# A change to a kernel

A Trainium2 kernel in raw Bass. Each change is traced through the code before it is run; then its result is given, and at the end why.

## The inputs

From the reference program:

~~~python
kernel_name = 'mk_adaln_d2_jaxref_r8_2ca892'
~~~

The reference program's inputs, by name, type and shape:

~~~text
L0_attn_x: float32 [2, 2048, 128]
L0_attn_Wq: float32 [128, 128]
L0_attn_Wk: float32 [128, 128]
L0_attn_Wv: float32 [128, 128]
L0_attn_Wo: float32 [128, 128]
L0_attn_alpha_raw: float32 [1, 16, 1, 1]
L0_attn_beta_raw: float32 [1, 16, 1, 1]
L0_ffn_Wqkv: float32 [6, 128, 3072]
L0_ffn_q_scale: float32 [6, 64]
L0_ffn_k_scale: float32 [6, 64]
L0_ffn_Wo: float32 [6, 1024, 128]
L0_ffn_ln_g: float32 [6, 128]
L0_ffn_ln_b: float32 [6, 128]
L0_ffn_W1: float32 [6, 128, 682]
L0_ffn_b1: float32 [6, 682]
L0_ffn_W2: float32 [6, 341, 128]
L0_ffn_b2: float32 [6, 128]
L0_c: float32 [2, 128]
L0_wmod: float32 [128, 768]
L1_attn_ln1_w: float32 [128]
L1_attn_ln1_b: float32 [128]
L1_attn_q_w: float32 [64, 128]
L1_attn_q_b: float32 [64]
L1_attn_k_w: float32 [64, 128]
L1_attn_k_b: float32 [64]
L1_attn_v_w: float32 [128, 128]
L1_attn_v_b: float32 [128]
L1_attn_o_w: float32 [128, 128]
L1_attn_o_b: float32 [128]
L1_attn_ln2_w: float32 [128]
L1_attn_ln2_b: float32 [128]
L1_attn_f1_w: float32 [512, 128]
L1_attn_f1_b: float32 [512]
L1_attn_f2_w: float32 [128, 512]
L1_attn_f2_b: float32 [128]
L1_ffn_wqkv: float32 [2, 128, 1536]
L1_ffn_q_scale: float32 [2, 64]
L1_ffn_k_scale: float32 [2, 64]
L1_ffn_wo: float32 [2, 512, 128]
L1_ffn_ln_g: float32 [2, 128]
L1_ffn_ln_b: float32 [2, 128]
L1_ffn_w1: float32 [2, 128, 682]
L1_ffn_b1: float32 [2, 682]
L1_ffn_w2: float32 [2, 341, 128]
L1_ffn_b2: float32 [2, 128]
L1_c: float32 [2, 128]
L1_wmod: float32 [128, 768]
~~~

## The kernel

This version passes the check below. Parts that the changes do not touch are left out, as marked.

~~~python
from contextlib import ExitStack, contextmanager
from dataclasses import dataclass
import numpy as np
import concourse.bass as bass
from concourse import mybir
from concourse.bass import ds
F32, BF16, I32 = mybir.dt.float32, mybir.dt.bfloat16, mybir.dt.int32
ACT = mybir.ActivationFunctionType
ALU = mybir.AluOpType
AX = mybir.AxisListType
LN_EPS = 1e-5
TILES = 32
ROWS = 2 * 2049
class Steps:
    def __init__(self, eng, sem):
        self.eng, self.sem, self.base, self.n = eng, sem, 0, 0
    def __call__(self, ins, settle=True):
        self.n += 1
        ins.then_inc(self.sem, 1)
        if settle:
            self.eng.wait_ge(self.sem, self.base + self.n)
        return self.base + self.n
    def settle(self):
        self.eng.wait_ge(self.sem, self.base + self.n)
    def turn(self, before, i, per):
        self.base, self.n = before + i * per, 0
@contextmanager
def stage_semaphores(nc, prefix):
    taken = []
    def take(name):
        taken.append(nc.alloc_semaphore(name=f"{prefix}_{name}"))
        return taken[-1]
    yield take
    nc.clear_and_free_semaphores(taken)
    nc.all_engine_barrier()
def wait(eng, sem, value):
    if not isinstance(value, int) or value > 0:
        eng.wait_ge(sem, value)
# ... lines 39 to 44 left out
def inverse_root(step, nc, out, x, half, tmp, newtons=3):
    step(nc.vector.tensor_scalar(out.bitcast(I32), x.bitcast(I32), -0.5, 1597463007.0, ALU.mult, ALU.add))
    step(nc.vector.tensor_scalar(half, x, -0.5, None, ALU.mult))
    for _ in range(newtons):
        step(nc.vector.tensor_tensor(tmp, out, out, ALU.mult))
        step(nc.vector.tensor_tensor(tmp, tmp, half, ALU.mult))
        step(nc.vector.scalar_tensor_tensor(out, tmp, 1.5, out, ALU.add, ALU.mult))
def group_stats(nc, dve, step, x, mean, rstd, bufs):
    st, mv, var, half, tmp = bufs
    for g in range(8):
# ... lines 55 to 59 left out
        step(nc.vector.tensor_scalar(var[:, 4 * g:4 * g + 4], mv[:, :, 1], LN_EPS, None, ALU.add))
    inverse_root(step, nc, rstd[:, :], var[:, :], half[:, :], tmp[:, :])
def modulated_group(nc, step, x, mean, rstd, out, mods, g, layer, part, done):
    for j in range(4):
        T = 4 * g + j
        step(nc.vector.tensor_scalar(out[:, j, :], x[:, T, :], mean[:, T:T + 1], rstd[:, T:T + 1], ALU.subtract, ALU.mult), settle=(j == 3))
    k = g // 4 + 2 * layer
# ... lines 67 to 124 stand in the diff
        keep = lambda n, shape, dt=F32: ctx.enter_context(nc.sbuf_tensor(f"da_{n}", shape, dt))
        mem = keep("mem", [128, 64, 128])
        ident = keep("ident", [128, 128])
        block01 = keep("block01", [128, 16])
        trans_a = keep("trans_a", [128, DH, N_SUB])
# ... lines 130 to 136 stand in the diff
            h = sb("h", [128, 2, 4, 128])
            w3 = sb("w3", [128, 384])
            qs = sb("qs", [128, SUB, 128])
            ks = sb("ks", [128, SUB, 128])
            vs = sb("vs", [128, SUB, H, DH + 1])
            state = sb("state", [128, 2, DH, 128])
# ... lines 143 to 148 stand in the diff
            ones_set = sem("ones_set")
            state_init, factors = sem("state_init"), sem("factors")
            multiplied, summed, outer, updated = ([sem(f"{n}_{part}") for part in ("decay", "write")] for n in ("multiplied", "summed", "outer", "updated"))
            k_forget = hT[:, :].rearrange("p (t d) -> p t d", t=SUB)
            def over_rows(k):
                return k.rearrange("p (h e o) -> p e h o", e=DH, o=1).to_broadcast([128, DH, H, DH])
            def blocks(a):
                return a.rearrange("p e (h r) -> p e h r", r=DH)
# ... lines 157 to 170 stand in the diff
                    sp.wait_ge(ones_set, 1)
                    sp.dma_start(qkv_dram[2].rearrange("(s t) d -> s t d", t=SUB), vs[:, :, :, :].rearrange("s t h e -> s t (h e)")).then_inc(stored, 16)
                    sp.wait_ge(stored, 32)
                    sp.wait_ge(k_normed, 1)
                    sp.dma_start(qkv_dram[1].rearrange("(s t) d -> s t d", t=SUB), ks[:, :, :]).then_inc(stored, 16)
# ... lines 176 to 182 stand in the diff
                        for i in range(4):
                            last = nc.tensor.transpose(ps[g % 2][:, 128 * i:128 * i + 128], h[:, g % 2, i, :], ident[:, :])
                        last.then_inc(hT_ps, 1)
                    pe.wait_ge(hT_done, 8)
                    for t in range(SUB):
                        wait(pe, q_out, t - 3)
                        wait(pe, v_out, t - 3)
                        nc.tensor.matmul(ps[2 + t % 4][:, 0:384], hT[:, t:4096:SUB], w3[:, :], start=True, stop=True).then_inc(proj_ps, 1)
                    for t in range(SUB):
                        for part in range(2):
                            pe.wait_ge(multiplied[part], t + 1)
                            for e in range(DH):
                                last = nc.tensor.matmul(ps[2 + part][:, 0:128], ident[:, :], prod[:, part, e, :], start=(e == 0), stop=(part == 0 and e == DH - 1))
                            if part == 1:
                                last = nc.tensor.matmul(ps[3][:, 0:128].rearrange("p (h d) -> p h d", d=DH), ident[:, :], vs[:, t, :, 0:DH], start=False, stop=True)
                            last.then_inc(summed[part], 1)
                    pe.wait_ge(state_done, 1)
                    pe.wait_ge(v_out, SUB)
                    for j in range(4):
                        wait(pe, tr_done, 2 * (j - 1))
                        for i in range(4):
                            n = 4 * j + i
                            last = nc.tensor.transpose(ps[j % 2][:, 128 * i:128 * i + 128], (state[:, 0, n, :] if n < DH else prod[:, 1, n - DH, :]), ident[:, :])
# ... lines 206 to 212 stand in the diff
                        act.wait_ge(hT_ps, g + 1)
                        nc.scalar.activation(hT[:, 512 * g:512 * g + 512], ps[g % 2][:, :], ACT.Copy).then_inc(hT_done, 1)
                    for t in range(SUB):
                        act.wait_ge(proj_ps, t + 1)
                        nc.scalar.activation(qs[:, t, :], ps[2 + t % 4][:, 0:128], ACT.Copy).then_inc(q_out, 1)
                        nc.scalar.activation(ks[:, t, :], ps[2 + t % 4][:, 128:256], ACT.Copy).then_inc(k_out, 1)
                        nc.scalar.activation(vs[:, t, :, 0:DH], ps[2 + t % 4][:, 256:384].rearrange("p (h e) -> p h e", e=DH), ACT.Copy).then_inc(v_out, 1)
                    for j in range(4):
                        act.wait_ge(tr_ps, j + 1)
                        dst = (trans_a if j < 2 else trans_b)[:, 4 * (j % 2):4 * (j % 2) + 4, :]
                        nc.scalar.activation(dst, ps[j % 2][:, :].rearrange("p (i s) -> p i s", i=4), ACT.Copy).then_inc(tr_done, 2)
                @block.gpsimd
                def _(pool):
                    nc.gpsimd.memset(vs[:, :, :, DH:DH + 1], 1.0).then_inc(ones_set, 1)
# ... lines 227 to 234 stand in the diff
                    dve.wait_ge(sig_exp, 2)
                    for v, f in ((alpha, -0.5), (beta, 2.0)):
# ... lines 237 to 246 stand in the diff
                    step(nc.vector.tensor_scalar(rk_x[:, :], rk_x[:, :], 1e-24, None, ALU.max))
                    inverse_root(step, nc, rk[:, :], rk_x[:, :], rk_half[:, :], rk_tmp[:, :])
                    kg = kf.rearrange("p (g e) -> p g e", e=DH)
                    rkg = rk[:, :].rearrange("p (g o) -> p g o", o=1).to_broadcast([128, SUB * H, DH])
                    nc.vector.tensor_tensor(kg, kg, rkg, ALU.mult).then_inc(k_normed, 1)
                    dve.wait_ge(k_normed, 1)
                    dve.wait_ge(v_out, SUB)
                    dve.wait_ge(stored, 32)
                    vb = vs[:, :, :, 0:DH]
                    per_head = lambda a: a[:, :].rearrange("p (o h u) -> p o h u", o=1, u=1).to_broadcast([128, SUB, H, DH])
                    nc.vector.tensor_tensor(vb, vb, per_head(beta), ALU.mult).then_inc(factors, 1)
                    nc.vector.tensor_tensor(k_forget.rearrange("p t (h e) -> p t h e", e=DH), ks[:, :, :].rearrange("p t (h e) -> p t h e", e=DH), per_head(alpha), ALU.mult).then_inc(factors, 1)
                    step(nc.vector.memset(state[:, :, :, :], 0.0))
                    for e in range(DH):
                        nc.vector.memset(blocks(state[:, 0, :, :])[:, e, :, e], 1.0).then_inc(state_init, 1)
                    dve.wait_ge(state_init, DH)
                    dve.wait_ge(factors, 2)
                    def multiply(part, t):
                        wait(dve, updated[part], t)
                        nc.vector.tensor_tensor(blocks(prod[:, part, :, :]), blocks(state[:, part, :, :]), over_rows(k_forget[:, t, :]), ALU.mult).then_inc(multiplied[part], 1)
                    def update(part, t):
                        dve.wait_ge(summed[part], t + 1)
                        u = ps[2 + part][:, 0:128].rearrange("p (o h r) -> p o h r", o=1, r=DH).to_broadcast([128, DH, H, DH])
                        nc.vector.tensor_tensor(blocks(prod[:, part, :, :]), u, over_rows(ks[:, t, :]), ALU.mult).then_inc(outer[part], 1)
                        dve.wait_ge(outer[part], t + 1)
                        nc.vector.tensor_tensor(state[:, part, :, :], state[:, part, :, :], prod[:, part, :, :], ALU.add).then_inc(updated[part], 1)
                    multiply(0, 0)
                    for t in range(SUB):
                        multiply(1, t)
                        update(0, t)
                        if t + 1 < SUB:
                            multiply(0, t + 1)
                        update(1, t)
                    for part in range(2):
                        dve.wait_ge(updated[part], SUB)
                    step(nc.vector.tensor_copy(prod[:, 1, :, :].rearrange("p d (h e) -> p e h d", e=DH), blocks(state[:, 1, :, :])))
                    dve.sem_inc(state_done, 1)
        with ExitStack() as c3:
            sb = lambda n, shape, dt=F32: c3.enter_context(nc.sbuf_tensor(f"da_{n}", shape, dt))
            ps = [c3.enter_context(nc.psum_tensor(f"da_psb{i}", [128, 512], F32)) for i in range(4)]
# ... lines 287 to 290 left out
            m_init, a_built, m_ps, m_done, wide, wide_ps, mem_done, seq = (sem("c_" + n) for n in ("m_init", "a_built", "m_ps", "m_done", "wide", "wide_ps", "mem_done", "seq"))
            with nc.Block() as block:
                @block.gpsimd
                def _(pool):
                    def emit(s, par):
                        wait(pool, m_ps, 2 * (s - 1))
                        for b in range(2):
                            src = trans_a[:, :, ds(64 * b + s, 1)].rearrange("p e (o n) -> p (n o) e", o=1).to_broadcast([128, 16, DH])
                            nc.gpsimd.tensor_tensor(a_bd[:, par, b, :].rearrange("p (h e) -> p h e", e=DH), src,
                                                    block01[:, :].rearrange("p (h o) -> p h o", o=1).to_broadcast([128, 16, DH]), ALU.mult).then_inc(a_built, 1)
                    pairs(pool, 64, emit)
                @block.tensor
                def _(pe):
                    pe.wait_ge(m_init, 1)
                    def emit(s, par):
                        for b in range(2):
                            pe.wait_ge(a_built, 2 * s + b + 1)
                            wait(pe, m_done, 2 * (s - 1) + b + 1)
                            nc.tensor.matmul(ps[b][:, 0:DH], a_bd[:, par, b, :], mT[:, b, ds(s, 1), :].rearrange("p o d -> p (o d)"),
                                             start=True, stop=True).then_inc(m_ps, 1)
                    pairs(pe, 64, emit)
                    for n in range(16):
                        pe.wait_ge(wide, n + 1)
                        wait(pe, mem_done, n - 1)
                        for i in range(4):
                            last = nc.tensor.transpose(ps[2 + n % 2][:, 128 * i:128 * i + 128], m_bd[:, n % 2, i, :], ident[:, :])
                        last.then_inc(wide_ps, 1)
                @block.scalar
                def _(act):
                    for n in range(16):
                        act.wait_ge(wide_ps, n + 1)
                        nc.scalar.activation(mem[:, 4 * n:4 * n + 4, :], ps[2 + n % 2][:, :].rearrange("p (i c) -> p i c", i=4), ACT.Copy).then_inc(mem_done, 1)
                @block.vector
                def _(dve):
                    step = Steps(dve, seq)
                    step(nc.vector.tensor_scalar(tenth[:, :], block01[:, :], 0.1, None, ALU.mult))
                    nc.vector.memset(mT[:, :, 0:1, :], 0.0).then_inc(m_init, 1)
                    def emit(s, par):
                        for b in range(2):
                            dve.wait_ge(m_ps, 2 * s + b + 1)
                            nc.vector.tensor_tensor(mT[:, b, ds(s + 1, 1), :].rearrange("p o d -> p (o d)"), ps[b][:, 0:DH],
                                                    trans_b[:, :, ds(64 * b + s, 1)].rearrange("p d n -> p (d n)"), ALU.add).then_inc(m_done, 1)
                    pairs(dve, 64, emit)
                    dve.wait_ge(m_done, 128)
                    dve.wait_ge(m_init, 1)
                    for n in range(16):
                        wait(dve, wide_ps, n - 1)
                        for i in range(4):
                            c = 4 * n + i
                            src = mT[:, c // 32, 2 * (c % 32), :]
                            last = nc.vector.tensor_tensor(m_bd[:, n % 2, i, :].rearrange("p (h d) -> p h d", d=DH),
                                                           src.rearrange("p (o d) -> p o d", o=1).to_broadcast([128, 16, DH]),
                                                           tenth[:, :].rearrange("p (h o) -> p h o", o=1).to_broadcast([128, 16, DH]), ALU.mult)
                        last.then_inc(wide, 1)
        with ExitStack() as c4:
# ... lines 346 to 362 left out
            S = {n: sem("t_" + n) for n in (
# ... lines 364 to 389 left out
            with nc.Block() as block:
                @block.sync
                def _(sp):
                    sp.dma_start(w_o[:, :], w_oT).then_inc(S["const"], 16)
                    sp.dma_start(causal[:, :], tables["causal64"]).then_inc(S["const"], 16)
                    sp.dma_start(ident_bf[:, :], tables["ident_bf"]).then_inc(S["const"], 16)
                    for i in range(-1, TILES + LAST):
                        t = i + 1
                        if live(t):
                            wait(sp, S["padded"], count(t - 2))
                            wait(sp, S["attq_ps"], count(t - 2))
                            sp.dma_start(q_in[:, t % 2, :], qkv_dram[0][t * 128:t * 128 + 128, :]).then_inc(qk_loaded[t % 2], 16)
                            sp.dma_start(k_in[:, t % 2, :], qkv_dram[1][t * 128:t * 128 + 128, :]).then_inc(qk_loaded[t % 2], 16)
                        t = i - 2
                        if live(t):
                            wait(sp, S["o_done"], count(t - 2))
                            for half_ in range(2):
                                sp.dma_start(v_in[64 * half_:64 * half_ + 64, t % 2, :, :],
                                             qkv_dram[2][t * 128:t * 128 + 128, :].rearrange("(c k) d -> k c d", c=2)).then_inc(v_loaded[t % 2], 16)
                @block.gpsimd
                def _(pool):
                    pool.wait_ge(S["zeroed"], 2)
                    for i in range(TILES + 2):
                        t = i
                        if live(t):
                            pool.wait_ge(qk_loaded[t % 2], loads(t, 32))
                            wait(pool, S["kT_ps"], count(t - 2))
                            nc.gpsimd.tensor_copy(q_pad[:, t % 2, :, 0:DH], q_in[:, t % 2, :].rearrange("p (h e) -> p h e", e=DH))
                            nc.gpsimd.tensor_copy(k_pad[:, t % 2, :, 0:DH], k_in[:, t % 2, :].rearrange("p (h e) -> p h e", e=DH)).then_inc(S["padded"], 1)
                        t = i - 2
                        if live(t):
                            wait(pool, S["o_done"], count(t - 2))
                            nc.gpsimd.tensor_copy(mem_t[:, t % 2, :, :], mem[:, 2 * t:2 * t + 2, :]).then_inc(S["mem_ready"], 1)
                @block.tensor
                def _(pe):
# ... lines 425 to 490 left out
                    def prob_transposes(i):
                        t = i - 2
                        if live(t):
                            wait(pe, S["kT_done"], count(i))
                            wait(pe, S["pT_done"], count(t - 1, 2))
                            pe.wait_ge(S["exped"], count(t, 2))
# ... lines 497 to 518 left out
                def _(act):
                    def emit(i):
                        if live(i):
                            act.wait_ge(S["qT_ps"], i + 1)
                            wait(act, S["s_done"], i - 1)
                            nc.scalar.activation(q_T[:, i % 2, :], t_ps[0][:, :], ACT.Copy).then_inc(S["qT_done"], 1)
# ... lines 525 to 528 left out
                        nc.scalar.activation(att_q[:, i % 4, a:b], o_ps[:, 0, 256 + a:256 + b], ACT.Copy).then_inc(S["attq_done"], 1)
                        if live(i):
                            act.wait_ge(S["kT_ps"], i + 1)
                            nc.scalar.activation(k_T[:, i % 2, :], t_ps[1][:, :], ACT.Copy).then_inc(S["kT_done"], 1)
                        t = i - 2
                        if live(t):
                            wait(act, S["o_done"], t)
                            for j in range(2):
                                act.wait_ge(S["pT_ps"], 2 * t + j + 1)
                                nc.scalar.activation(p_T[:, j, :, :], t_ps[j][:, :].rearrange("p (h q) -> p h q", h=4), ACT.Copy).then_inc(S["pT_done"], 1)
                        t = i - 1
                        if live(t):
                            for h in range(2):
                                act.wait_ge(S["shifted"], 2 * t + h + 1)
                                ph = p[:, t % 2, 2 * h:2 * h + 2, :, :]
                                nc.scalar.activation(ph, ph, ACT.Exp, scale=float(DH) ** -0.5).then_inc(S["exped"], 1)
# ... lines 545 to 547 left out
                def _(dve):
                    def normalise(i):
                        t = i - 3
                        if live(t):
                            dve.wait_ge(S["o_done"], t + 1)
                            wait(dve, S["scaled"], t)
                            nc.vector.reciprocal(recip[:, :, :].rearrange("x p (j h) -> x j p h", j=2), O_VIEW[:, :, :, :, 8]).then_inc(S["rec_done"], 1)
# ... lines 555 to 569 left out
                    def shift(i):
                        t = i - 1
                        if live(t):
                            dve.wait_ge(S["s_done"], t + 1)
                            wait(dve, S["pT_ps"], 2 * (t - 2) + 2)
                            for h in range(2):
# ... lines 576 to 579 left out
                                wide = neg_max[:, 2 * h:2 * h + 2, :].rearrange("x h (g o) -> x h g o", o=1).to_broadcast([128, 2, 4, 64])
# ... lines 581 to 590 left out
def feed_stage(nc, name, xr, mods, layer, z, x_rows):
    with ExitStack() as ctx:
        sb = lambda n, shape, dt=F32: ctx.enter_context(nc.sbuf_tensor(f"{name}_{n}", shape, dt))
        sem = ctx.enter_context(stage_semaphores(nc, name))
        st, mv = sb("st", [128, 4, 6]), sb("mv", [128, 4, 2])
        mean, var, rstd, half, tmp = (sb(n, [128, 32]) for n in ("mean", "var", "rstd", "half", "tmp"))
        seq, h_ready = sem("seq"), sem("h_ready")
        stored = [sem("stored0"), sem("stored1")]
        with nc.Block() as block:
            @block.vector
            def _(dve):
                step = Steps(dve, seq)
                group_stats(nc, dve, step, xr, mean, rstd, (st, mv, var, half, tmp))
                for g in range(8):
                    modulated_group(nc, step, xr, mean, rstd, z[:, 4 * g:4 * g + 4, :], mods, g, layer, 1, h_ready)
            @block.sync
            def _(sp):
                for g in range(8):
                    sp.wait_ge(h_ready, g + 1)
                    r = 512 * g + g // 4 + 1
                    sp.dma_start(x_rows[r:r + 512, :].rearrange("(t p) d -> p t d", p=128), z[:, 4 * g:4 * g + 4, :]).then_inc(stored[g % 2], 16)
                for j in range(2):
                    sp.wait_ge(stored[j], 64)
def residual_stage(nc, name, xr, mods, k0, z, out=None):
    with ExitStack() as ctx:
        sem = ctx.enter_context(stage_semaphores(nc, name))
        scaled, added, stored = sem("scaled"), sem("added"), sem("stored")
        with nc.Block() as block:
            @block.sync
            def _(sp):
                if out is not None:
                    for g in range(8):
                        sp.wait_ge(added, g + 1)
                        t = 4 * (g % 4)
                        sp.dma_start(out[g // 4].rearrange("(t p) d -> p t d", p=128)[:, t:t + 4, :], xr[:, 4 * g:4 * g + 4, :]).then_inc(stored, 16)
                    sp.wait_ge(stored, 128)
            @block.vector
            def _(dve):
                for g in range(8):
                    k = k0 + g // 4
                    z4 = z[:, 4 * g:4 * g + 4, :]
                    nc.vector.tensor_tensor(z4, z4, mods[:, k:k + 1, 5, :].to_broadcast([128, 4, 128]), ALU.mult).then_inc(scaled, 1)
                for g in range(8):
                    dve.wait_ge(scaled, g + 1)
                    x4 = xr[:, 4 * g:4 * g + 4, :]
                    nc.vector.tensor_tensor(x4, x4, z[:, 4 * g:4 * g + 4, :], ALU.add).then_inc(added, 1)
def linear_block_stage(nc, xr, mods, z, x_rows, W, tables):
    F, NT, NG = 64, TILES, TILES // 4
    with ExitStack() as ctx:
        sb = lambda n, shape, dt=F32: ctx.enter_context(nc.sbuf_tensor(f"la_{n}", shape, dt))
        pb = lambda n, shape=(128, 512): ctx.enter_context(nc.psum_tensor(f"la_{n}", list(shape), F32))
        sem = ctx.enter_context(stage_semaphores(nc, "la"))
# ... lines 643 to 670 left out
        S = {n: sem(n) for n in names}
        pool_steps = sem("pool_steps")
        stored = [sem("stored0"), sem("stored1")]
# ... lines 674 to 688 left out
        with nc.Block() as block:
            @block.sync
            def _(sp):
                for dst, src in loads:
                    sp.dma_start(dst, src).then_inc(S["const"], 16)
                for g in range(NG):
                    sp.wait_ge(S["z_done"], g + 1)
                    r = 512 * g + g // 4 + 1
                    sp.dma_start(x_rows[r:r + 512, :].rearrange("(t p) d -> p t d", p=128), four(z, g)).then_inc(stored[g % 2], 16)
                for j in range(2):
                    sp.wait_ge(stored[j], 16 * NG // 2)
            @block.tensor
            def _(pe):
# ... lines 702 to 790 left out
            def _(act):
# ... lines 792 to 853 left out
            def _(pool):
# ... lines 855 to 883 left out
            def _(dve):
                step = Steps(dve, S["seq"])
# ... lines 886 to 959 left out
def local_block_stage(nc, name, depth, heads, window, x, x_rows, mid_rows, v_rows, weights, tables):
    U = heads // 2
    W = window
# ... lines 963 to 965 left out
    HU = U // 2
# ... lines 967 to 975 left out
    with ExitStack() as ctx:
        sb = lambda n, shape, dt=F32: ctx.enter_context(nc.sbuf_tensor(f"{name}_{n}", shape, dt))
        pb = lambda n, shape=(128, 512), dt=F32: ctx.enter_context(nc.psum_tensor(f"{name}_{n}", list(shape), dt))
        sem = ctx.enter_context(stage_semaphores(nc, name))
# ... lines 980 to 992 left out
        x_in = sb("x_in", [128, 2, 128])
# ... lines 994 to 1035 left out
        S = {n: sem(n) for n in (
            "consts_in", "zeroed",
            "rep_in", "wq_in0", "wq_in1", "wv_in0", "wv_in1", "wo_in", "wf_in", "wd_in", "xin_in0", "xin_in1", "rot_in0", "rot_in1", "fin_in", "mid_stored", "new_stored",
            "v_stored00", "v_stored01", "v_stored10", "v_stored11", "v2_in00", "v2_in01", "v2_in10", "v2_in11", "sp_turn",
            "xT_ps", "proj_ps", "qkT_ps", "v_ps", "score_ps", "pT_ps", "pv_ps", "oT_ps", "y_ps", "fT_ps", "gate_ps", "up_ps", "down_ps",
            "sq_done", "val_done", "xT_done", "qkT_done", "kprev_done", "exp_done", "pT_done", "oT_done", "logs", "root_done",
# ... lines 1042 to 1129 left out
        with nc.Block() as block:
            @block.sync
            def _(sp):
                W_ = weights
# ... lines 1134 to 1155 left out
                def load_scales(k):
# ... lines 1157 to 1160 left out
                    for j, nm in enumerate(("q_scale", "k_scale")):
                        src = W_[nm]
# ... lines 1163 to 1267 left out
            def _(pe):
# ... lines 1269 to 1474 left out
            def _(act):
                nc.scalar.preload_act_table_set("natural_log_exp_and_others")
                def load_projections(k, h):
                    n = 128 * HU
                    src = weights["qkv"][layer_of(k, 0), :, :].rearrange("p (j n) -> p j n", j=3)
# ... lines 1480 to 1501 left out
                def out_copy(k, T, hf):
                    t, h = item(T, hf, AT_OUT)
                    if live(k, t):
                        act.wait_ge(S["oT_ps"], halves(k, t, h))
                        wait(act, S["y_ps"], tiles_(k, t - 1))
                        nc.scalar.activation(outT[:, HU * h:HU * h + HU, :], ps_t[1][:, 0:128 * HU].rearrange("x (u q) -> x u q", u=HU), ACT.Copy).then_inc(S["oT_done"], 1)
                def roots(k, T):
                    t = T - TO_ROOT
                    if live(k, t):
                        act.wait_ge(S["clamped"], tiles_(k, t))
                        wait(act, S["root_done"], tiles_(k, t - 1))
                        nc.scalar.activation(nw_l[:, :], nw_x[:, :], ACT.Ln, scale=2.0).then_inc(S["logs"], 1)
                        act.wait_ge(S["logs"], tiles_(k, t))
                        wait(act, S["normed"], halves(k, t - 2, 1))
                        nc.scalar.activation(rnorm[:, t % 2, :], nw_l[:, :], ACT.Exp, scale=-0.5).then_inc(S["root_done"], 1)
                def val_copy(k, T, hf):
                    t, h = item(T, hf, AT_VAL)
                    if live(k, t):
# ... lines 1520 to 1525 left out
                        src = ps_v[hf][:, 0:128 * HU].rearrange("x (u p d) -> x u p d", u=HU, p=2)
                        v = val[:, tp, h, :, 0:64]
                        dst = v.rearrange("x (p u) d -> x u p d", p=2) if NB == 4 else v.rearrange("x (u p) d -> x u p d", p=2)
                        nc.scalar.activation(dst, src, ACT.Copy).then_inc(S["val_done"], 1)
                def exponentials(k, T, hf):
                    t, h = item(T, hf, AT_SOFTMAX)
                    if live(k, t):
                        act.wait_ge(S["shifted"], halves(k, t, h))
                        nc.scalar.activation(probs[:, h, :], probs[:, h, :], ACT.Exp).then_inc(S["exp_done"], 1)
                def prob_copy(k, T, hf):
                    t, h = item(T, hf, AT_PV)
                    if live(k, t):
                        act.wait_ge(S["pT_ps"], halves(k, t, h))
                        wait(act, S["pv_ps"], halves(k, t, h - 1))
                        nc.scalar.activation(probsT[:, :, :], ps_t[2 - NS][:, :].rearrange("x (i q) -> x i q", i=4), ACT.Copy).then_inc(S["pT_done"], 1)
                def input_copy(k, T):
                    t = T - TO_XT
                    if live(k, t):
# ... lines 1544 to 1546 left out
                        nc.scalar.activation(xT[:, t % 2, :], ps_x[:, 0:128], ACT.Copy).then_inc(S["xT_done"], 1)
                def previous_keys(k, T):
                    t = T - TO_ROOT
                    if live(k, t) and live(k, t - 1):
# ... lines 1551 to 1553 left out
                        nc.scalar.activation(qkT[:, mine, :, 0:W], qkT[:, before, :, 128:128 + W], ACT.Copy, scale=frame[:, 0:1]).then_inc(S["kprev_done"], 1)
                def deviation_roots(k, T):
                    t0 = T - TO_LN
                    if live(k, t0):
# ... lines 1558 to 1560 left out
                        nc.scalar.activation(f_r[:, :], f_l[:, :], ACT.Exp, scale=-0.5).then_inc(S["ln_root"], 1)
# ... lines 1562 to 1569 left out
                def affine(k, T):
                    t0 = T - TO_FT
                    if live(k, t0):
# ... lines 1573 to 1577 left out
                        nc.scalar.activation(f_normT[:, :], ps_x[:, 0:256], ACT.Identity, bias=ln_gb[:, 1:2], scale=ln_gb[:, 0:1]).then_inc(S["fT_done"], 1)
                def gates(k, T):
                    t0 = T - TO_UP
                    if live(k, t0):
                        for c, (c0, cn) in enumerate(CH):
                            act.wait_ge(S["gate_ps"], groups_(k, t0, 2, 1 + c // 2))
                            wait(act, S["hidden_done"], groups_(k, t0 - 2))
                            nc.scalar.activation(gate[0:cn, c, :], ps_gate[c][0:cn, :], ACT.Gelu, bias=b_up[0:cn, 1, c:c + 1], scale=1.0).then_inc(S["gelu_done"], 1)
# ... lines 1586 to 1625 left out
            def _(dve):
# ... lines 1627 to 1635 left out
                def normalise(k, T, hf):
                    t, h = item(T, hf, AT_OUT)
                    if live(k, t):
# ... lines 1639 to 1641 left out
                        nc.vector.reciprocal(sums, O_VIEW[:, :, :, 64]).then_inc(S["rec_done"], 1)
# ... lines 1643 to 1647 left out
                def shift(k, T, hf):
                    t, h = item(T, hf, AT_SOFTMAX)
                    if live(k, t):
# ... lines 1651 to 1657 left out
                        wide = neg_max[:, h, :].rearrange("x (p u o) -> x p u o", p=2, o=1).to_broadcast([128, 2, HU, 2 * W])
                        nc.vector.tensor_tensor(dst, S_VIEW, wide, ALU.add).then_inc(S["shifted"], 1)
                def rotate(k, T, hf, s):
                    t, h = item(T, hf, AT_PROJ)
                    if live(k, t):
# ... lines 1663 to 1672 left out
                        nc.vector.tensor_tensor(R4(sin_part[:, j % 2, :]), qkp[:, :, :, ::-1, :], cs[:, :, 1, :, :, :].to_broadcast([128, 2, 4, 2, 32]), ALU.mult).then_inc(S["rotated"], 1)
                        nc.vector.tensor_reduce(sumsq[:, t % 2, j, :], squares[:, j % 2, :].rearrange("x (g d) -> x g d", g=8), AX.X, ALU.add).then_inc(S["ss_done"], 1)
# ... lines 1675 to 1681 left out
                def add_output(k, T):
                    t = T - TO_OUT
                    if live(k, t):
                        dve.wait_ge(S["y_ps"], tiles_(k, t))
                        x_t = x[:, ds(tile_of(k, t), 1), :].rearrange("p o d -> p (o d)")
                        nc.vector.tensor_tensor(x_t, ps_q[0][:, 0:128], x_t, ALU.add).then_inc(S["mid_done"], 1)
                def deviations(k, T):
                    t0 = T - TO_LN
                    if live(k, t0):
# ... lines 1691 to 1702 left out
                        nc.vector.tensor_tensor(f_x[:, :], f_x[:, :], mean_var[:, :, 1], ALU.add).then_inc(S["var_done"], 1)
# ... lines 1704 to 1719 left out
                def add_group(k, T):
                    t0 = T - TO_DOWN
                    if live(k, t0):
# ... lines 1723 to 1725 left out
                        nc.vector.tensor_tensor(x_g, ps_x[:, 256:512], x_g, ALU.add).then_inc(S["new_done"], 1)
# ... lines 1727 to 1741 left out
            def _(pool):
# ... lines 1743 to 1762 left out
                def add_parts(k, T, hf, s):
                    t, h = item(T, hf, AT_PROJ)
                    if live(k, t):
# ... lines 1766 to 1768 left out
                        nc.gpsimd.tensor_tensor(qk[:, t % 2, h, s, :], cos_part[:, j % 2, :], sin_part[:, j % 2, :], ALU.add).then_inc(S["added"], 1)
# ... lines 1770 to 1778 left out
                def deviation_refine(k, T):
                    t0 = T - TO_LN
                    if live(k, t0):
# ... lines 1782 to 1789 left out
                        nc.gpsimd.tensor_tensor(f_a[:, :], f_a[:, :], three_halves[:, 0:2], ALU.add).then_inc(S["ln_chain"], 1)
# ... lines 1791 to 1807 left out
                bodies(pool, emit)
def two_layer_kernel(nc, t, out):
    dram = lambda n, shape: nc.dram_tensor(n, shape, F32, kind="Internal").ap()
    qkv = [dram(f"l0_{n}", [4096, w]) for n, w in (("q", 128), ("k", 128), ("v", 144))]
    v_rows = [dram(f"v_rows{l}", [2, 2, w + 128, n]) for l, w, n in ((0, 32, 520), (1, 64, 260))]
    x_rows, mid_rows = dram("x_rows", [ROWS, 128]), dram("mid_rows", [ROWS, 128])
    with ExitStack() as ctx:
# ... lines 1815 to 1823 stand in the diff
        local_block_stage(nc, "L0", 6, 16, 32, z, x_rows, mid_rows, v_rows[0], {k: t["L0_ffn_" + v] for k, v in names.items()}, t)
# ... lines 1825 to 1841 stand in the diff
    angle = (np.arange(n, dtype=np.float32)[:, None] * inv[None, :]).astype(np.float32).astype(np.float64)
    base = (half.astype(np.float64) + 0.4 * dim) / (1.4 * dim)
    scale = base[None, :] ** ((np.arange(n) % 128 - 64) / (window // 2))[:, None]
    out = np.zeros((n, 2, 2, dim))
    for a, f in ((0, 8.0 * np.sqrt(2.0) * scale), (1, np.sqrt(2.0) / scale)):
        out[:, a, 0, :] = np.tile(np.cos(angle) * f, 2)
        out[:, a, 1, :] = np.concatenate([-np.sin(angle) * f, np.sin(angle) * f], 1)
    frame = np.tile(base, 4) ** (128 / (window // 2))
    return out.reshape(n, 256).astype(np.float32), frame.reshape(128, 1).astype(np.float32)
def window_masks(window, tiles):
    r, c = np.arange(128)[:, None], np.arange(2 * window)[None, :]
    near = (c >= r % window) & (c <= r % window + window)
    m = np.zeros((tiles, 128, 2 * window), np.float32)
# ... lines 1855 to 1857 left out
def shape_constants():
    p = np.arange(128)
    c = {"ident": np.eye(128, dtype=np.float32), "ident_bf": np.eye(128, dtype=np.float32).astype(mybir.dt.np(BF16)),
         "zeros": np.zeros((16, 128), np.float32), "zero_rows": np.zeros((64, 520), np.float32), "block01": (p[:, None] // 8 == np.arange(16)[None, :]).astype(np.float32),
# ... lines 1862 to 1867 left out
def kernel(**inputs):
# ... lines 1869 to 1872 left out
    arrays = {}
    for name, a in inputs.items():
# ... lines 1875 to 1877 left out
        arrays[name] = np.ascontiguousarray(a)
    arrays.update(shape_constants())
    t = {n: nc.dram_tensor("in_" + n, a.shape, mybir.dt.from_np(a.dtype), kind="ExternalInput").ap() for n, a in arrays.items()}
# ... lines 1881 to 1884 left out
~~~

## The check

Each version is built for the chip and then run in the instruction-level simulator with its race detector on. The run must end, and the outputs must be finite and agree with the reference within bounds. A version can fail by a data race, a semaphore race, a deadlock, NaN or inf, wrong values, a read of memory that it has not written, or a refusal by the build. The simulator fills memory that was never written with NaN and refuses most reads of bytes that still belong to an earlier tile.

## Change 1, to the kernel above

~~~diff
--- before.py
+++ after.py
@@ -67,58 +67,7 @@
     vec = lambda i: mods[:, k:k + 1, 3 * part + i, :].to_broadcast([128, 4, 128])
     step(nc.vector.tensor_tensor(out, out, vec(1), ALU.mult))
     nc.vector.tensor_tensor(out, out, vec(0), ALU.add).then_inc(done, 1)
-def modulation_stage(nc, mods, c_rows, w_mod):
-    with ExitStack() as ctx:
-        sb = lambda n, shape, dt=F32: ctx.enter_context(nc.sbuf_tensor(f"mod_{n}", shape, dt))
-        sem = ctx.enter_context(stage_semaphores(nc, "mod"))
-        c = sb("c", [128, 4])
-        e = sb("e", [128, 4])
-        silu = sb("silu", [128, 4])
-        wide = sb("wide", [128, 4, 128])
-        w = sb("w", [128, 2, 768])
-        sign = sb("sign", [128, 128])
-        mag = sb("mag", [128, 128])
-        ps = [[ctx.enter_context(nc.psum_tensor(f"mod_ps{k}{j}", [128, 512], F32)) for j in range(2)] for k in range(4)]
-        loaded, exped, wide_done, product, seq = sem("loaded"), sem("exped"), sem("wide_done"), sem("product"), sem("seq")
-        with nc.Block() as block:
-            @block.sync
-            def _(sp):
-                for l in range(2):
-                    sp.dma_start(w[:, l, :], w_mod[l]).then_inc(loaded, 16)
-                    for b in range(2):
-                        sp.dma_start(c[:, 2 * l + b:2 * l + b + 1], c_rows[l][b, :].rearrange("(p o) -> p o", o=1)).then_inc(loaded, 16)
-            @block.scalar
-            def _(act):
-                act.wait_ge(loaded, 96)
-                nc.scalar.activation(e[:, :], c[:, :], ACT.Exp, scale=-1.0).then_inc(exped, 1)
-            @block.tensor
-            def _(pe):
-                pe.wait_ge(loaded, 96)
-                pe.wait_ge(wide_done, 1)
-                for k in range(4):
-                    for j in range(2):
-                        last = nc.tensor.matmul(ps[k][j][:, 0:384], wide[:, k, :], w[:, k // 2, 384 * j:384 * j + 384], start=True, stop=True)
-                last.then_inc(product, 1)
-            @block.vector
-            def _(dve):
-                step = Steps(dve, seq)
-                dve.wait_ge(exped, 1)
-                step(nc.vector.tensor_scalar(e[:, :], e[:, :], 1.0, None, ALU.add))
-                step(nc.vector.reciprocal(e[:, :], e[:, :]))
-                step(nc.vector.tensor_tensor(silu[:, :], e[:, :], c[:, :], ALU.mult))
-                nc.vector.tensor_copy(wide[:, :, :], silu[:, :].rearrange("p (k o) -> p k o", o=1).to_broadcast([128, 4, 128])).then_inc(wide_done, 1)
-                dve.wait_ge(product, 1)
-                for k in range(4):
-                    for j in range(2):
-                        src = ps[k][j]
-                        out = mods[:, k, 3 * j:3 * j + 3, :]
-                        step(nc.vector.tensor_copy(out[:, 0, :], src[:, 0:128]))
-                        step(nc.vector.tensor_scalar(out[:, 1, :], src[:, 128:256], 1.0, None, ALU.add))
-                        step(nc.vector.tensor_scalar(sign[:, :], src[:, 256:384], 0.0, 2.0, ALU.is_ge, ALU.mult))
-                        step(nc.vector.tensor_scalar(mag[:, :], src[:, 256:384], -1.0, 0.25, ALU.mult, ALU.max))
-                        step(nc.vector.scalar_tensor_tensor(mag[:, :], src[:, 256:384], 0.25, mag[:, :], ALU.max, ALU.max))
-                        step(nc.vector.scalar_tensor_tensor(out[:, 2, :], sign[:, :], -1.0, mag[:, :], ALU.add, ALU.mult))
-def delta_attention_stage(nc, x_dram, xr, mods, w_qkvT, w_oT, alpha_raw, beta_raw, tables, qkv_dram):
+def delta_attention_stage(nc, x_dram, xr, mods, c_rows, w_mod, cleared, w_qkvT, w_oT, alpha_raw, beta_raw, tables, qkv_dram):
     H, DH, SUB, N_SUB = 16, 8, 32, 128
     with ExitStack() as ctx:
         sem = ctx.enter_context(stage_semaphores(nc, "da"))
@@ -130,7 +79,8 @@
         trans_b = keep("trans_b", [128, DH, N_SUB])
         with ExitStack() as c2:
             sb = lambda n, shape, dt=F32: c2.enter_context(nc.sbuf_tensor(f"da_{n}", shape, dt))
-            ps = [c2.enter_context(nc.psum_tensor(f"da_psa{i}", [128, 512], F32)) for i in range(8)]
+            banks = c2.enter_context(nc.psum_tensor("da_psa", [128, 8, 512], F32))
+            ps = [banks[:, i, :] for i in range(8)]
             hT = sb("hT", [128, 4096])
             st, mv = sb("st", [128, 4, 6]), sb("mv", [128, 4, 2])
             mean, var, rstd, half, tmp = (sb(n, [128, 32]) for n in ("mean", "var", "rstd", "half", "tmp"))
@@ -143,6 +93,11 @@
             prod = sb("prod", [128, 2, DH, 128])
             rk, rk_half, rk_tmp, rk_x = (sb(n, [128, SUB * H]) for n in ("rk", "rk_half", "rk_tmp", "rk_x"))
             alpha, beta = sb("alpha", [128, H]), sb("beta", [128, H])
+            mod_in, x_in, exped, wide_done, product, mods_done, rows_cleared = (sem(n) for n in ("mod_in", "x_in", "exped", "wide_done", "product", "mods_done", "rows_cleared"))
+            c_in, c_exp, silu = sb("c_in", [128, 4]), sb("c_exp", [128, 4]), sb("silu", [128, 4])
+            w_m = state[:, :, :, :].rearrange("p a e x -> p (a e x)")[:, 0:1536].rearrange("p (l n) -> p l n", l=2)
+            wide = rk[:, :].rearrange("p (k d) -> p k d", k=4)
+            sign, mag = prod[:, 0, :, :], prod[:, 1, :, :]
             loaded, seq, h_ready, hT_ps, hT_done = (sem(n) for n in ("loaded", "seq", "h_ready", "hT_ps", "hT_done"))
             proj_ps, q_out, k_out, v_out, sig_exp = (sem(n) for n in ("proj_ps", "q_out", "k_out", "v_out", "sig_exp"))
             k_normed, stored, state_done, tr_ps, tr_done = (sem(n) for n in ("k_normed", "stored", "state_done", "tr_ps", "tr_done"))
@@ -157,14 +112,22 @@
             with nc.Block() as block:
                 @block.sync
                 def _(sp):
+                    for l in range(2):
+                        for b in range(2):
+                            sp.dma_start(c_in[:, 2 * l + b:2 * l + b + 1], c_rows[l][b, :].rearrange("(p o) -> p o", o=1)).then_inc(mod_in, 16)
+                        sp.dma_start(w_m[:, l, :], w_mod[l]).then_inc(mod_in, 16)
                     for b in range(2):
-                        sp.dma_start(xr[:, 16 * b:16 * b + 16, :], x_dram[b].rearrange("(t p) d -> p t d", p=128)).then_inc(loaded, 16)
+                        sp.dma_start(xr[:, 16 * b:16 * b + 16, :], x_dram[b].rearrange("(t p) d -> p t d", p=128)).then_inc(x_in, 16)
                     sp.dma_start(ident[:, :], tables["ident"]).then_inc(loaded, 16)
                     sp.dma_start(block01[:, :], tables["block01"]).then_inc(loaded, 16)
                     for j in range(3):
                         sp.dma_start(w3[:, 128 * j:128 * j + 128], w_qkvT[j]).then_inc(loaded, 16)
                     sp.dma_start(alpha[:, :], alpha_raw.rearrange("a h b c -> (a b c) h").partition_broadcast(128)).then_inc(loaded, 16)
                     sp.dma_start(beta[:, :], beta_raw.rearrange("a h b c -> (a b c) h").partition_broadcast(128)).then_inc(loaded, 16)
+                    for a in cleared:
+                        n = a.shape[0] // 2049
+                        sp.dma_start(a.rearrange("(n r) d -> n r d", r=2049)[:, 0, :], tables["zeros"][0:n, :]).then_inc(rows_cleared, 16)
+                    sp.wait_ge(rows_cleared, 32)
                     sp.wait_ge(q_out, SUB)
                     sp.dma_start(qkv_dram[0].rearrange("(s t) d -> s t d", t=SUB), qs[:, :, :]).then_inc(stored, 16)
                     sp.wait_ge(v_out, SUB)
@@ -176,7 +139,14 @@
                     sp.wait_ge(stored, 48)
                 @block.tensor
                 def _(pe):
-                    pe.wait_ge(loaded, 144)
+                    pe.wait_ge(mod_in, 96)
+                    pe.wait_ge(wide_done, 1)
+                    for k in range(4):
+                        for j in range(2):
+                            last = nc.tensor.matmul(ps[2 * k + j][:, 0:384], wide[:, k, :], w_m[:, k // 2, 384 * j:384 * j + 384], start=True, stop=True)
+                    last.then_inc(product, 1)
+                    pe.wait_ge(loaded, 112)
+                    pe.wait_ge(mods_done, 6)
                     for g in range(8):
                         pe.wait_ge(h_ready, g + 1)
                         wait(pe, hT_done, g - 1)
@@ -206,7 +176,13 @@
                         last.then_inc(tr_ps, 1)
                 @block.scalar
                 def _(act):
-                    act.wait_ge(loaded, 144)
+                    act.wait_ge(mod_in, 96)
+                    nc.scalar.activation(c_exp[:, :], c_in[:, :], ACT.Exp, scale=-1.0).then_inc(exped, 1)
+                    act.wait_ge(product, 1)
+                    by_part = mods[:, :, :, :].rearrange("p k (j i) d -> p (k j) i d", i=3)
+                    nc.scalar.activation(by_part[:, :, 0, :], banks[:, :, 0:128], ACT.Copy).then_inc(mods_done, 1)
+                    nc.scalar.activation(by_part[:, :, 1, :], banks[:, :, 128:256], ACT.Copy, bias=1.0).then_inc(mods_done, 1)
+                    act.wait_ge(loaded, 112)
                     nc.scalar.activation(alpha[:, :], alpha[:, :], ACT.Exp, scale=-1.0).then_inc(sig_exp, 1)
                     nc.scalar.activation(beta[:, :], beta[:, :], ACT.Exp, scale=-1.0).then_inc(sig_exp, 1)
                     for g in range(8):
@@ -227,8 +203,21 @@
                 @block.vector
                 def _(dve):
                     step = Steps(dve, seq)
-                    dve.wait_ge(loaded, 144)
+                    dve.wait_ge(exped, 1)
+                    step(nc.vector.tensor_scalar(c_exp[:, :], c_exp[:, :], 1.0, None, ALU.add))
+                    step(nc.vector.reciprocal(c_exp[:, :], c_exp[:, :]))
+                    step(nc.vector.tensor_tensor(silu[:, :], c_exp[:, :], c_in[:, :], ALU.mult))
+                    nc.vector.tensor_copy(wide[:, :, :], silu[:, :].rearrange("p (k o) -> p k o", o=1).to_broadcast([128, 4, 128])).then_inc(wide_done, 1)
+                    dve.wait_ge(x_in, 32)
                     group_stats(nc, dve, step, xr, mean, rstd, (st, mv, var, half, tmp))
+                    dve.wait_ge(product, 1)
+                    raw = banks[:, :, 256:384]
+                    nc.vector.tensor_scalar(sign, raw, 0.0, 2.0, ALU.is_ge, ALU.mult).then_inc(mods_done, 1)
+                    nc.vector.tensor_scalar(mag, raw, -1.0, 0.25, ALU.mult, ALU.max).then_inc(mods_done, 1)
+                    dve.wait_ge(mods_done, 4)
+                    step(nc.vector.scalar_tensor_tensor(mag, raw, 0.25, mag, ALU.max, ALU.max))
+                    nc.vector.scalar_tensor_tensor(mods[:, :, :, :].rearrange("p k (j i) d -> p (k j) i d", i=3)[:, :, 2, :], sign, -1.0, mag, ALU.add, ALU.mult).then_inc(mods_done, 2)
+                    dve.wait_ge(mods_done, 6)
                     for g in range(8):
                         wait(dve, hT_ps, g - 1)
                         modulated_group(nc, step, xr, mean, rstd, h[:, g % 2, :, :], mods, g, 0, 0, h_ready)
@@ -237,10 +226,10 @@
                         step(nc.vector.tensor_scalar(v[:, :], v[:, :], 1.0, None, ALU.add))
                         step(nc.vector.reciprocal(v[:, :], v[:, :]))
                         step(nc.vector.tensor_scalar(v[:, :], v[:, :], f, None, ALU.mult))
-                    dve.wait_ge(k_out, SUB)
                     flat = prod[:, :, :, :].rearrange("p a e x -> p (a e x)")
                     kf = ks[:, :, :].rearrange("p t d -> p (t d)")
                     for j in range(2):
+                        dve.wait_ge(k_out, SUB // 2 * (j + 1))
                         part = slice(2048 * j, 2048 * j + 2048)
                         step(nc.vector.tensor_tensor(flat, kf[:, part], kf[:, part], ALU.mult))
                         step(nc.vector.tensor_reduce(rk_x[:, 256 * j:256 * j + 256], flat.rearrange("p (g e) -> p g e", e=DH), AX.X, ALU.add))
@@ -1815,9 +1804,7 @@
         mods = ctx.enter_context(nc.sbuf_tensor("mods", [128, 4, 6, 128], F32))
         xr = ctx.enter_context(nc.sbuf_tensor("xr", [128, TILES, 128], F32))
         z = ctx.enter_context(nc.sbuf_tensor("z", [128, TILES, 128], F32))
-        zero_rows(nc, (x_rows, mid_rows), t["zeros"])
-        modulation_stage(nc, mods, [t["L0_c"], t["L1_c"]], [t["L0_wmod"], t["L1_wmod"]])
-        delta_attention_stage(nc, t["L0_attn_x"], xr, mods, [t["L0_attn_WqT"], t["L0_attn_WkT"], t["L0_attn_WvT"]], t["L0_attn_WoT"],
+        delta_attention_stage(nc, t["L0_attn_x"], xr, mods, [t["L0_c"], t["L1_c"]], [t["L0_wmod"], t["L1_wmod"]], (x_rows, mid_rows), [t["L0_attn_WqT"], t["L0_attn_WkT"], t["L0_attn_WvT"]], t["L0_attn_WoT"],
                               t["L0_attn_alpha_raw"], t["L0_attn_beta_raw"], t, qkv)
         feed_stage(nc, "feed0", xr, mods, 0, z, x_rows)
         names = dict(qkv="Wqkv", out="Wo", w1="W1", w2="W2", b1="b1", b2="b2", ln_g="ln_g", ln_b="ln_b", q_scale="q_scale", k_scale="k_scale")
@@ -1825,17 +1812,6 @@
         linear_block_stage(nc, xr, mods, z, x_rows, {k[8:]: v for k, v in t.items() if k.startswith("L1_attn_")}, t)
         local_block_stage(nc, "L1", 2, 8, 64, z, x_rows, mid_rows, v_rows[1], {k: t["L1_ffn_" + v.lower()] for k, v in names.items()}, t)
         residual_stage(nc, "res1", xr, mods, 2, z, out)
-def zero_rows(nc, arrays, zeros):
-    with stage_semaphores(nc, "zr") as sem, nc.Block() as block:
-        stored = sem("stored")
-        @block.sync
-        def _(sp):
-            total = 0
-            for a in arrays:
-                n = a.shape[0] // 2049
-                sp.dma_start(a.rearrange("(n r) d -> n r d", r=2049)[:, 0, :], zeros[0:n, :]).then_inc(stored, 16)
-                total += 16
-            sp.wait_ge(stored, total)
 def rotary_table(window, n=2048, dim=64):
     half = np.arange(0, dim, 2, dtype=np.float32)
     inv = (np.float32(1.0) / np.float32(10000.0) ** (half / np.float32(dim))).astype(np.float32)
~~~

### Trace

1. The hunks, in order.
- Hunk 1: `modulation_stage` is removed, with its barrier. `delta_attention_stage` gains `c_rows, w_mod, cleared`.
- Hunk 2: eight PSUM tensors become one `banks` [128, 8, 512], with `ps[i] = banks[:, i, :]`.
- Hunk 3: seven new semaphores. New tiles `c_in, c_exp, silu`. Aliases: `w_m` on `state`, `wide` on `rk`, `sign`/`mag` on `prod`.
- Hunk 4 (SP): six DMAs on `mod_in`. The `xr` loads move to `x_in`. Two zero-row DMAs go on `rows_cleared`.
- Hunk 5 (PE): eight matmuls into banks 0 to 7, then waits `loaded` 112 and `mods_done` 6.
- Hunk 6 (ACT): Exp of `c_in`, then two Copy reads of `banks` into `mods`, each `mods_done` +1.
- Hunk 7 (DVE): the silu chain and `wide`, then three reads of `banks[:, :, 256:384]`, the first two with `mods_done` +1 each, and a last instruction on `sign` and `mag` with `mods_done` +2.
- Hunk 8: the `k_out` wait is split into 16 and 32.
- Hunks 9 and 10: the call is changed and `zero_rows` is removed.

2. DMA counts. `mod_in` gets 2 × (2 + 1) = 6 DMAs, total 96, and ACT and PE wait for the full 96. `x_in` gets 2 DMAs, total 32, and DVE waits for 32. `loaded` gets ident, block01, three `w3`, alpha and beta, which is 7 × 16 = 112; the old 144 included the two `xr` loads. `rows_cleared` gets two arrays, total 32, and SP waits for 32. Every wait is a full total.

3. Waits dropped. DVE no longer waits on `loaded`. It touches `alpha` and `beta` after `dve.wait_ge(sig_exp, 2)`, and ACT raises that only after `act.wait_ge(loaded, 112)`. DVE reads `c_in` after `exped` 1, which follows `act.wait_ge(mod_in, 96)`. The zero rows land before SP leaves the stage, and `x_rows` is first used in `feed_stage`, after the stage barrier.

4. Alias shapes. `state` holds 2 × 8 × 128 = 2048 floats, and `w_m` takes the first 1536 as [128, 2, 768]. `rk` holds 32 × 16 = 512 = 4 × 128 floats, which matches `wide`. `sign` and `mag` are [128, 8, 128], as is `raw`. In `by_part`, `(k j)` has k stride 768 and j stride 384, so the two merge into index 2k + j, the same as `ps[2 * k + j]`. Each matmul writes 384 columns into its own bank with `start=True`.

5. Are the aliases overwritten too early?
- `rk` is rewritten by `inverse_root` and `state` by the memset. Both come on DVE after `dve.wait_ge(product, 1)`.
- `product` rides on the last matmul, and the Trainium skill ("TensorE: Matmul & The Clock Gate") states that matmuls complete in program order.
- `prod` is rewritten as `flat` after `dve.wait_ge(mods_done, 6)`.
All three rewrites are ordered behind their readers.

6. Operands. Each DVE instruction has at most one PSUM input, `raw`. `scalar_tensor_tensor(mag, raw, 0.25, mag, ...)` has `raw` in PSUM and `mag` in SBUF. All outputs are fp32 in SBUF. Whether the builder accepts `ACT.Copy, bias=1.0` is not shown by the printed lines, and the Trainium skill does not say. The verdict does not rest on it.

7. `mods_done` by hand. ACT gives +1, +1. DVE gives +1 (sign), +1 (mag), and later +2.
- `dve.wait_ge(mods_done, 4)` stands before the +2 instruction, so only the four single increments can have been issued. The value 4 needs all four.
- The value 6 needs the +2 as well.
- Neither wait can be met by a partial set of increments, and no cycle forms, since ACT's two copies depend only on `product`.
- PE's transposes into banks 0 and 1 wait for 6, so all readers of the banks are finished by then.

8. Do ACT and DVE read the same banks with nothing between them?
- ACT runs `act.wait_ge(product, 1)`, then reads `banks[:, :, 0:128]` and `banks[:, :, 128:256]`.
- DVE runs `dve.wait_ge(product, 1)`, then `tensor_scalar(sign, raw, ...)` and `tensor_scalar(mag, raw, ...)` on `banks[:, :, 256:384]`.
- Both engines cover banks 0 to 7 on all 128 partitions.
- DVE's wait on ACT's increments, `dve.wait_ge(mods_done, 4)`, comes after its first two reads.
- The DVE waits before those reads are `exped`, `x_in`, its own `seq` and `product`. `exped` is raised by ACT's Exp, which precedes the copies, so it orders nothing about them.
- ACT waits on nothing that DVE raises after its reads.

9. Does the overlap count as a fault? The Trainium skill ("PSUM — Partial Sum Buffer") states that two different engines on one bank × quadrant collide, a ScalarE read with a VectorE read included, even at disjoint columns. In the removed stage only DVE read these banks. In time, `group_stats` sits between `wide_done` and DVE's reads, so ACT's copies probably finish first. No semaphore guarantees that order: the pair is unordered on every schedule. The part of `group_stats` in lines 55 to 59 is left out, but it receives no semaphore other than that of `step`. This is an unordered PSUM bank conflict.

10. The third read, `scalar_tensor_tensor(mag, raw, 0.25, mag, ...)`, follows `mods_done` 4. It is therefore ordered after ACT's copies and after the write of `mag`. The last instruction reads `mag` after the `step` settle and `sign` after the same wait of 4.

11. The `k_out` split. `ks` is [128, 32, 128], flattened as `(t d)`.
- For j = 0, columns 0 to 2047 are t = 0 to 15, and the wait is 16 × 1 = 16.
- For j = 1, columns 2048 to 4095 are t = 16 to 31, and the wait is 32.
- `k_out` has one producer, ACT, at one increment per t, so 16 covers t = 0 to 15.
- ACT's later writes go to t ≥ 16, which are disjoint bytes from the j = 0 read.
The in-place normalisation of `ks` follows the wait for 32.

12. Later use of `ps`. Banks 0 and 1 serve the transposes and banks 2 to 5 the projections, with unchanged waits. Each group opens with `start=True` or a transpose, so the earlier contents do not carry over. SBUF grows by three 16-byte rows.

13. Weighing. The counts, aliases, values and the `k_out` split all close. One fault stands on the printed lines: ACT's copies out of `banks` and DVE's `sign` and `mag` reads share all eight banks, released by the same `product` wait, with no order between them. A build refusal of the biased Copy would come earlier but is not shown. A pass remains possible if the detector goes by actual overlap in time or ignores read against read. The forecast is a data race reported as a PSUM bank conflict.

Verdict before the run: it fails with a data race (chance of passing: 35 in 100).

### Result

The version failed with a data race.

~~~text
PsumBankConflict: PSUM bank conflict (core 0): DVE READ(da_psa) and the earlier Activation READ(da_psa) both use PSUM bank 0, partitions 0-31, and nothing orders them: the earlier instruction is Activation instruction #3 and engine DVE is only synchronized with Activation instructions through #1.
Prior Instruction I-862 : ACT Activation out=[dt.float32@mods_set+128:[[3072, 128], [384, 8], [1, 128]]] in=[dt.float32@da_psa_set+128:[[4096, 128], [512, 8], [1, 128]], 1, 1, 0] func=ActivationFunctionType.Copy  update:S[da_mods_done]++1
Current Instruction I-1167 : DVE TensorScalarPtr wait:S[da_product]>=1 out=[dt.float32@da_prod_set:[[2048, 128], [1, 1024]]] in=[dt.float32@da_psa_set+256:[[4096, 128], [512, 8], [1, 128]], 0, 2] op0=AluOpType.is_ge reverse0=False op1=AluOpType.mult reverse1=False apply_transpose=False is_tensor_scalar_addr=False is_scalar_tensor_tensor=False is_tensor_tensor_scan=False negate_second_output=False  update:S[da_mods_done]++1
  Fil
~~~

## Trying a fix

Steps 8 and 9 found this: Activation #3 is the `banks[:, :, 128:256]` copy (I-862), DVE's `sign` read is I-1167, and #1 is the Exp behind `exped`. The repair can order both ACT copies before DVE's first `raw` read; `mods_done` 2 does so.

~~~diff
--- before.py
+++ after.py
@@ -212,4 +212,5 @@
                     group_stats(nc, dve, step, xr, mean, rstd, (st, mv, var, half, tmp))
                     dve.wait_ge(product, 1)
+                    dve.wait_ge(mods_done, 2)
                     raw = banks[:, :, 256:384]
                     nc.vector.tensor_scalar(sign, raw, 0.0, 2.0, ALU.is_ge, ALU.mult).then_inc(mods_done, 1)
~~~

Only ACT's two copies can have raised `mods_done` before this wait, so 2 means both are complete; DVE's increments follow the wait in program order, and the waits for 4 and 6 keep their totals. ACT's copies need only `product`, so no cycle forms. What remains is a later fault hidden by the first, such as a wrong value from the biased Copy or a clash over the aliases; steps 5 and 11 make the aliases and the split look sound. Chance of passing: 90 in 100.

The patched version passed the check.

The run confirms that the patched version passes the check; it was not run on a chip. The patch cures the fault: DVE's first two reads now follow both ACT copies. The kept `product` wait becomes redundant there. The patch gives up the overlap of those reads with the copies. The order could also be reversed, with ACT's copies behind all three DVE reads, but then the `mods_done` counts would have to change.

## Why change 1 failed

The rule comes from the Trainium skill ("PSUM — Partial Sum Buffer"): ScalarE and VectorE must not access one bank × quadrant at once, read against read and disjoint columns included. In the removed `modulation_stage` only DVE read these banks. If the accesses overlap on a chip, it raises `PSUM_COLLISION` and colliding reads mostly return wrong data. `group_stats` stands before DVE's reads, but no semaphore orders them against ACT's copies.

The trace in hindsight. Steps 8 and 9 decided the case, and they hold.

The first result settles two doubts. The build accepts `ACT.Copy, bias=1.0` (step 6). The detector flags read against read by missing order (step 13).

Step 9 rested partly on the left-out lines of `group_stats`, and its timing remark was a guess. The patched version adds one wait only, so the rest of the change, including the aliases of step 5 and the `k_out` split of step 11, passed in the simulator together with it. No run tested any of these hunks alone.

To carry over. When two of TensorE, ScalarE and VectorE access one PSUM bank × quadrant, by reads or writes, check that semaphore waits, direct or through a third engine, or a barrier like the one between this kernel's stages, place one access after the completion of the other. A wait of both readers on the matmul's semaphore does not order the readers against each other. Disjoint columns and read-only access do not separate two engines within one bank × quadrant.
